# Zero-padding of the expert regions and the loads of the first row tiles in the expert FFN

A Trainium2 kernel in raw Bass, reviewed for correctness before it was run.

## The reference

~~~python
import numpy as np
import jax
import jax.numpy as jnp
def _softmax(x, axis=-1):
    return jax.nn.softmax(x, axis=axis)
def _gelu(x):
    return jax.nn.gelu(x, approximate=True)
def _silu(x):
    return jax.nn.silu(x)
def _sigmoid(x):
    return jax.nn.sigmoid(x)
def _layernorm(x, axis=-1, eps=1e-05):
    m = jnp.mean(x, axis=axis, keepdims=True)
    v = jnp.var(x, axis=axis, keepdims=True)
    return (x - m) / jnp.sqrt(v + eps)
def _scatter_add(tgt, idx, src, axis=0):
    return tgt.at[idx].add(src)
def _segment_sum(src, seg, n):
    return jax.ops.segment_sum(src, seg, n)
kernel_name = 'mk_adj_ffn_d1_adj_r2_adc160'
def setup_inputs(seed: int=0):
    np.random.seed(seed)
    _w = jnp.asarray
    def _rec_inputs():
        import jax
        import jax.numpy as jnp
        _gk = jax.random.key(seed)
        x = -0.0005207 + 1.001 * jax.random.normal(jax.random.fold_in(_gk, 1), (2048, 256), jnp.float32)
        _a = jax.random.bernoulli(jax.random.fold_in(_gk, 2), 0.00390625, (2048, 2048))
        adj = _a.astype(jnp.int32)
        return (x, adj)
    x, adj = _rec_inputs()
    def _L0_gnn_setup():
        import jax, jax.numpy as jnp
        import numpy as np
        HEAD_SIZE = 8
        QK_DIM = 256
        V_DIM = 256
        N = 2048
        ATT_DIM = QK_DIM // HEAD_SIZE
        SCALE = ATT_DIM ** (-0.5)
        NEG_FILL = jnp.float32(-9000000000000000.0)
        key = jax.random.key(seed)
        k1, k2, k3, k4 = jax.random.split(key, 4)
        x1 = jax.random.normal(k1, (N, QK_DIM), dtype=jnp.float32)
        x2 = jax.random.normal(k2, (N, QK_DIM), dtype=jnp.float32)
        v = jax.random.normal(k3, (N, V_DIM), dtype=jnp.float32)
        adj = jax.random.randint(k4, (N, N), 0, 2, dtype=jnp.int32)
        return {'x1': x1, 'x2': x2, 'v': v, 'adj': adj}
    _L0_gnn_all = _L0_gnn_setup()
    _L0_gnn_in = {k: v for k, v in _L0_gnn_all.items() if k in ('x2', 'v')}
    del _L0_gnn_all
    def _L0_ffn_setup():
        import jax, jax.numpy as jnp
        import numpy as np
        TOP_K = 2
        key = jax.random.key(seed)
        ks = jax.random.split(key, 7)
        B, S, D = (4, 2048, 256)
        E, H = (16, 4 * 256)
        s_in = 1.0 / np.sqrt(D)
        s_h = 1.0 / np.sqrt(H)
        return {'x': jax.random.normal(ks[0], (B, S, D), dtype=jnp.float32), 'Wg': jax.random.normal(ks[1], (D, E), dtype=jnp.float32) * s_in, 'bg': jnp.zeros((E,), dtype=jnp.float32), 'W1': jax.random.normal(ks[2], (E, D, H), dtype=jnp.float32) * s_in, 'b1': jnp.zeros((E, H), dtype=jnp.float32), 'W2': jax.random.normal(ks[3], (E, H, D), dtype=jnp.float32) * s_h, 'b2': jnp.zeros((E, D), dtype=jnp.float32)}
    _L0_ffn_all = _L0_ffn_setup()
    _L0_ffn_in = {k: v for k, v in _L0_ffn_all.items() if k in ('Wg', 'bg', 'W1', 'b1', 'W2', 'b2')}
    del _L0_ffn_all
    return {'x': x, 'adj': adj, 'L0_gnn_x2': _L0_gnn_in['x2'], 'L0_gnn_v': _L0_gnn_in['v'], 'L0_ffn_Wg': _L0_ffn_in['Wg'], 'L0_ffn_bg': _L0_ffn_in['bg'], 'L0_ffn_W1': _L0_ffn_in['W1'], 'L0_ffn_b1': _L0_ffn_in['b1'], 'L0_ffn_W2': _L0_ffn_in['W2'], 'L0_ffn_b2': _L0_ffn_in['b2']}
def reference(x, adj, L0_gnn_x2, L0_gnn_v, L0_ffn_Wg, L0_ffn_bg, L0_ffn_W1, L0_ffn_b1, L0_ffn_W2, L0_ffn_b2):
    import jax
    import jax.numpy as jnp
    def _L0_gnn_ref(x1, x2, v, adj):
        import jax, jax.numpy as jnp
        import numpy as np
        HEAD_SIZE = 8
        QK_DIM = 256
        V_DIM = 256
        N = 2048
        ATT_DIM = QK_DIM // HEAD_SIZE
        SCALE = ATT_DIM ** (-0.5)
        NEG_FILL = jnp.float32(-9000000000000000.0)
        n = x1.shape[0]
        q = x1.reshape(n, HEAD_SIZE, -1).transpose(1, 0, 2) * SCALE
        k = x2.reshape(n, HEAD_SIZE, -1).transpose(1, 0, 2)
        vv = v.reshape(n, HEAD_SIZE, -1).transpose(1, 0, 2)
        scores = jnp.einsum('hnd,hmd->hnm', q, k)
        scores = jnp.where(adj > 0, scores, NEG_FILL)
        attn = jax.nn.softmax(scores, axis=-1)
        out = jnp.einsum('hnm,hmd->hnd', attn, vv)
        return out.transpose(1, 0, 2).reshape(n, -1)
    def _L0_ffn_ref(x, Wg, bg, W1, b1, W2, b2):
        import jax, jax.numpy as jnp
        import numpy as np
        TOP_K = 2
        B, S, D = x.shape
        E = W1.shape[0]
        xf = x.reshape(-1, D)
        logits = xf @ Wg + bg
        w, idx = jax.lax.top_k(logits, TOP_K)
        w = jax.nn.softmax(w.astype(jnp.float32), axis=1).astype(x.dtype)
        onehot = jax.nn.one_hot(idx, E, dtype=x.dtype)
        combine = jnp.einsum('tk,tke->te', w, onehot)
        out = jnp.zeros_like(xf)
        for e in range(E):
            h = jax.nn.gelu(xf @ W1[e] + b1[e], approximate=False)
            y = h @ W2[e] + b2[e]
            out = out + combine[:, e:e + 1] * y
        return out.reshape(B, S, D)
    x = x + _L0_gnn_ref(_layernorm(x, axis=-1), L0_gnn_x2, L0_gnn_v, adj)
    x = x + _L0_ffn_ref(_layernorm(x, axis=-1)[None], L0_ffn_Wg, L0_ffn_bg, L0_ffn_W1, L0_ffn_b1, L0_ffn_W2, L0_ffn_b2)[0]
    return x
_drawn_inputs = setup_inputs
def setup_inputs(seed=0):
    import zlib
    import numpy as np
    out = dict(_drawn_inputs(seed))
    spreads = {'L0_ffn_bg': (0.0, 0.1), 'L0_ffn_b1': (0.0, 0.1), 'L0_ffn_b2': (0.0, 0.1)}
    factors = {}
    for name, (base, spread) in spreads.items():
        noise = np.random.default_rng([zlib.crc32(name.encode()), seed]).standard_normal(out[name].shape)
        drawn = base * np.exp(spread * noise) if base else spread * noise
        out[name] = jnp.asarray(drawn.astype(out[name].dtype))
    for name, factor in factors.items():
        out[name] = (out[name] * factor).astype(out[name].dtype)
    return out
~~~

## The kernel before

This version passed the check below.

Parts that the change does not touch are left out, as marked.

~~~python
from contextlib import ExitStack
import concourse.bass as bass
from concourse import mybir
F32, F32R, BF16, I32, U32 = mybir.dt.float32, mybir.dt.float32r, mybir.dt.bfloat16, mybir.dt.int32, mybir.dt.uint32
ALU = mybir.AluOpType
ACT = mybir.ActivationFunctionType
AX = mybir.AxisListType
def attend_and_route(nc, x, adj, x2, v, wg, bg, x1, slots_x, to_zero, routing):
    pick12, pos_all, diff_all, ahead, scattered = routing
    E = wg.shape[1]
    TOPK = 2
    N, D = x.shape
    H = 8
    DH = D // H
    P = 128
    NT = N // P
    KS = 3 * DH
    HALF = N // 2
    BANK = 512
    GRP = N // BANK
    BPG = BANK // P
    BATCH = 4
    SM = 4
    SCALE = DH ** -0.5
    MASKED = 9000000000000000.0
    EPS = 1e-5
# ... lines 27 to 33 left out
    DC = D // P
    REGION = N + P
    zero_parts = to_zero.rearrange("(i c p) d -> i c p d", i=NT, p=P)
    ctx = ExitStack()
    with ctx:
        def sb(name, shape, dt):
            return ctx.enter_context(nc.sbuf_tensor(name, shape, dt))
        def sem(name):
            return ctx.enter_context(nc.semaphore(name))
# ... lines 43 to 93 left out
        s_ps = [ctx.enter_context(nc.psum_tensor(f"s_ps{i}", [P, HALF], F32)) for i in range(2)]
        t_ps = [ctx.enter_context(nc.psum_tensor(f"t_ps{i}", [P, BANK], F32)) for i in range(2)]
        o_ps = ctx.enter_context(nc.psum_tensor("o_ps", [P, BANK], F32))
        a_ps = ctx.enter_context(nc.psum_tensor("a_ps", [P, BANK], F32))
# ... lines 98 to 116 left out
        DVE_GROUPS = [(0,), (0, 2)]
        ACT_GROUPS = [(1, 2, 3), (1, 3)]
# ... lines 119 to 121 left out
        FIRST, MID, LAST, DRAIN = range(4)
        def back(phase, it, h, d):
            if phase == FIRST and h < d or phase == DRAIN and h >= d:
                return None
            return (it, h - d) if h >= d else (it - 1, h - d + H)
        def wait(eng, s, value):
            if not isinstance(value, int) or value > 0:
                eng.wait_ge(s, value)
        def tiles(eng, step):
            step(FIRST, 0)
            step(MID, 1)
            step(MID, 2)
            with eng.Fori(3, NT - 1) as it:
                step(MID, it)
            step(LAST, NT - 1)
            step(DRAIN, NT)
        def to_route(it):
            return None if isinstance(it, int) and it < 2 else it - 2
        ACT_KEYS = (3, 7, 8, 9, 11, 15)
        def keys_of(q):
# ... lines 142 to 177 left out
        def _(pool):
# ... lines 179 to 189 left out
            def split_queries(t):
                wait(pool, xq_in, 16 * t + 16)
                if isinstance(t, int) and t == 0:
                    pool.wait_ge(ln_ready, 1)
                wait(pool, q_split, t)
# ... lines 195 to 217 left out
            NORM, PICK, SLOT = 12, 2, 8
# ... lines 219 to 239 left out
            def pick_experts(r):
                do = chain(r, NORM)
                pool.wait_ge(lg_ready, r + 1)
                if isinstance(r, int) and r == 0:
                    pool.wait_ge(consts_ready, 1)
                pool.sem_inc(pool_waited, 1)
# ... lines 246 to 265 left out
            def tile(phase, it):
                r = to_route(it)
                if phase in (FIRST, MID):
                    wait(pool, mask_done, 2 * it + 2)
                    pool.dma_start(adj_bf[:, :], adj_t[it + 1]).then_inc(adj_in, 16)
                if r is not None:
                    normalise(r)
                if phase in (FIRST, MID):
                    split_queries(it + 1)
                if r is not None:
                    pick_experts(r)
                if phase != FIRST:
# ... lines 278 to 280 left out
                    nc.gpsimd.tensor_tensor(out=x1_sb[:, :], in0=att[:, :], in1=x_res[:, :], op=ALU.add).then_inc(x1_ready, 1)
                if r is not None:
                    scatter(r)
            tiles(pool, tile)
# ... lines 285 to 288 left out
        def _(act):
# ... lines 290 to 313 left out
            def tile(phase, it):
                for h in range(H):
                    if phase in (FIRST, MID, LAST) and h == 1:
                        copy_queries(it, 1)
                    if h == 3 and to_route(it) is not None:
                        copy_rows(to_route(it))
                    two = back(phase, it, h, 2)
                    if two is not None:
                        copy_group(*two, 1)
                    prev = back(phase, it, h, 1)
                    if prev is not None:
                        t, g = prev
                        wait(act, row_ready, H * t + g + 1)
                        buf = scores[:, g % SM, :]
                        nc.scalar.activation(buf, buf, ACT.Exp, bias=row_min[:, 1, g % 4:g % 4 + 1], scale=-1.0,
                                             accum_out=row_sum[:, bass.ds(t * H + g, 1)]).then_inc(exp_done, 1)
                    if two is not None:
                        for grp in ACT_GROUPS[two[1] % 2][1:]:
                            copy_group(*two, grp)
                    if phase in (FIRST, MID) and h == 4:
                        copy_queries(it + 1, 0)
            def copy_rows(r):
# ... lines 336 to 338 left out
            def copy_group(t, g, grp):
                wait(act, t_done, GRP * (H * t + g) + grp + 1)
                if not (isinstance(t, int) and t == 0):
                    act.wait_ge(pv_done, 2 * t - 1 + g // BATCH)
                nc.scalar.copy(probsT[:, g, BPG * grp:BPG * grp + BPG, :],
# ... lines 344 to 347 left out
        def _(dve):
# ... lines 349 to 388 left out
            def slot_free(eng, t, g):
                if not (isinstance(t, int) and t == 0):
                    eng.wait_ge(pv_done, 2 * t - 1 + g // BATCH)
            def find_stats(r, step):
# ... lines 393 to 413 left out
            def find_experts(r, step):
                if step == 0:
                    dve.wait_ge(lg_done, r + 1)
                    wait(dve, picked, r)
                    if isinstance(r, int) and r == 0:
                        dve.wait_ge(wg_in, 32)
                    dve.wait_ge(row_normed, r + 1)
# ... lines 421 to 432 left out
            def route_step_at(it, h, half):
                r = to_route(it)
                if r is None:
                    return
                if h < 3 and 2 * h + half in (0, 1, 2, 4, 5):
                    find_stats(r, 2 * h + half)
                if h in (4, 5):
# ... lines 440 to 444 left out
            def tile(phase, it):
                for h in range(H):
                    u = H * it + h
                    if phase != DRAIN:
                        dve.wait_ge(s_done, 2 * u + 1)
                        dve.wait_ge(mask_done, 2 * it + 1)
                        if back(phase, it, h, SM) is not None:
                            dve.wait_ge(t_done, GRP * (u - SM) + GRP)
                        dve.sem_inc(dve_waited, 1)
                        nc.vector.tensor_tensor_reduce(
                            out=scores[:, h % SM, 0:HALF], in0=s_ps[0][:, :], in1=mask[:, 0:HALF], scale=1.0, scalar=3e38,
                            op0=ALU.add, op1=ALU.min, accum_out=row_min[:, 0, h % 4:h % 4 + 1]).then_inc(first_min, 1)
                    if phase in (FIRST, MID) and h == H - 1:
                        mask_half(it + 1, 0, first_min)
                    prev = back(phase, it, h, 2)
                    if prev is not None:
                        t, g = prev
                        slot_free(dve, t, g)
                        for grp in DVE_GROUPS[g % 2]:
# ... lines 464 to 466 left out
                            nc.vector.tensor_copy(out=probsT[:, g, BPG * grp:BPG * grp + BPG, :],
                                                  in_=t_ps[grp % 2][:, :].rearrange("p (c n) -> p c n", n=P)).then_inc(dve_ev, 1)
                    if phase != FIRST and h == 7:
                        dve.wait_ge(exp_done, H * it)
                        wait(dve, att_ready, it - 1)
# ... lines 472 to 475 left out
                        nc.vector.tensor_tensor(att[:, :].rearrange("p (h d) -> p h d", d=DH),
                                                a_ps[:, 0:D].rearrange("p (h d) -> p h d", d=DH),
                                                r_den[:, :].unsqueeze(2).to_broadcast([P, H, DH]), ALU.mult).then_inc(att_ready, 1)
                        if to_route(it) is not None:
                            copy_ranks(to_route(it))
                    route_step_at(it, h, 0)
                    if phase != DRAIN:
# ... lines 483 to 487 left out
                        nc.vector.tensor_tensor_reduce(
                            out=scores[:, h % SM, HALF:N], in0=s_ps[1][:, :], in1=mask[:, HALF:N], scale=1.0,
                            scalar=row_min[:, 0, h % 4:h % 4 + 1], op0=ALU.add, op1=ALU.min,
                            accum_out=row_min[:, 1, h % 4:h % 4 + 1]).then_inc(row_ready, 1)
                    if phase in (FIRST, MID) and h == H - 1:
                        mask_half(it + 1, 1, row_ready)
                    route_step_at(it, h, 1)
                    if prev is not None:
                        for grp in DVE_GROUPS[g % 2]:
                            if not grp:
                                continue
                            dve.wait_ge(t_done, GRP * (H * t + g) + grp + 1)
                            nc.vector.tensor_copy(out=probsT[:, g, BPG * grp:BPG * grp + BPG, :],
                                                  in_=t_ps[grp % 2][:, :].rearrange("p (c n) -> p c n", n=P)).then_inc(dve_ev, 1)
                    if phase != FIRST and h in (1, 5):
                        b = 2 * it - 2 + h // BATCH
                        dve.wait_ge(pv_done, b + 1)
# ... lines 505 to 513 left out
        def _(pe):
# ... lines 515 to 524 left out
            def transpose_queries(t, half):
                pe.wait_ge(q_split, t + 1)
                pe.wait_ge(hi_done, 2 * t + 2)
                if half == 0:
                    wait(pe, q_ev, 2 * t)
                    if to_route(t - 1) is not None:
                        pe.wait_ge(lg_step, 3 * (t - 3) + 1)
                else:
                    wait(pe, att_ready, t - 1)
                    if to_route(t - 1) is not None:
                        pe.wait_ge(ranks_ready, t - 2)
                    pe.wait_ge(q_ev, 2 * t + 1)
# ... lines 537 to 541 left out
            def score(t, h, half):
                u = H * t + h
                if half == 0:
                    pe.wait_ge(q_ev, 2 * t + 1 + h // BATCH)
                    wait(pe, first_min, u)
                    if isinstance(t, int) and t == 0:
                        keys_copied(pe, NT - 2)
                        keys_copied(pe, NT - 1)
# ... lines 550 to 570 left out
            def value_products(t, half, eighth):
                if eighth == 0:
# ... lines 573 to 575 left out
                    wait(pe, outT_ev, 2 * t + half)
                    if isinstance(t, int) and t == 0:
                        pe.wait_ge(v_in, 16)
                for c in range(eighth * NT // 8, (eighth + 1) * NT // 8):
# ... lines 580 to 594 left out
            def find_logits(r):
                pe.wait_ge(yT_ev, r + 1)
                if isinstance(r, int) and r == 0:
                    pe.wait_ge(wg_in, 32)
                for k in range(DC):
# ... lines 600 to 607 left out
            def transpose_out(phase, t):
                pe.wait_ge(outT_ev, 2 * t + 2)
                pe.wait_ge(q_ev, 2 * NT if phase in (LAST, DRAIN) else 2 * t + 5)
                if to_route(t + 1) is not None:
                    rank(to_route(t + 1))
                for half in range(2):
# ... lines 614 to 618 left out
            def tile(phase, it):
                for h in range(H):
                    ahead = phase in (FIRST, MID) or phase == LAST and h < H - 1
                    nxt = (it, h + 1) if h < H - 1 else (it + 1, 0)
                    prev = back(phase, it, h, 2)
                    if prev is not None:
                        transpose_probs(*prev, 0)
                        transpose_probs(*prev, 1)
                    if ahead:
                        score(*nxt, 0)
                    products = phase == DRAIN and h < 6 or phase == MID or phase == LAST or phase == FIRST and h >= 6
                    t, half = (it, 0) if h >= 6 else (it - 1, 0 if h < 2 else 1)
                    for i in range(2):
                        if products:
                            value_products(t, half, 2 * ((h - 6) % 4) + i)
                        if prev is not None:
                            transpose_probs(*prev, 2 + i)
                    if ahead:
                        score(*nxt, 1)
                    if h == 2 and to_route(it) is not None:
                        transpose_rows(to_route(it), 2 * NT if phase == DRAIN else 2 * it + 2)
                    if h == 3 and to_route(it) is not None:
                        find_logits(to_route(it))
                    if phase in (FIRST, MID) and h == 4:
                        transpose_queries(it + 1, 0)
                    if phase != FIRST and h == 6:
                        transpose_out(phase, it - 1)
                    if phase != DRAIN and h == 0:
                        transpose_queries(it, 1)
            tiles(pe, tile)
# ... lines 649 to 651 left out
def expert_ffn(nc, x1, w1, b1, w2, b2, out, slots_x, slots_y, routing):
    pick12, pos, diff, ahead, scattered = routing
    N, D = x1.shape
    E, _, HID = w1.shape
    P = 128
    NT = N // P
    TOPK = 2
    RES = 4
    DC = D // P
    HC = HID // P
    BANK = 512
    TILES = slots_y.shape[0] // P
    REGION = N + P
    assert TILES >= N * TOPK // P + E - 1 and TILES % 2 == 0 and N // P <= E
    FEWEST = N * TOPK // P // 2
    FEWEST_EARLY = (E - 1) // 2
    W1C, W2C = DC * HID, HC * D
    WC = W1C + W2C
# ... lines 670 to 675 left out
    with ctx:
        def sb(name, shape, dt):
            return ctx.enter_context(nc.sbuf_tensor(name, shape, dt))
        def sem(name):
            return ctx.enter_context(nc.semaphore(name))
# ... lines 681 to 721 left out
        h_ps = ctx.enter_context(nc.psum_tensor("h_ps", [P, HID], F32))
        ht_ps = ctx.enter_context(nc.psum_tensor("ht_ps", [P, HID], F32))
        y_ps = [ctx.enter_context(nc.psum_tensor(f"y_ps{i}", [P, BANK], F32)) for i in range(2)]
        xt_ps = ctx.enter_context(nc.psum_tensor("xt_ps", [P, BANK], F32))
# ... lines 726 to 728 left out
        zeros_ready = sem("zeros_ready")
        ends_ready, first_padded, padded = sem("ends_ready"), sem("first_padded"), sem("padded")
        places_ready = sem("places_ready")
        w1_in, w2_in, b1_in, b2_in = ([sem(f"{n}_in{i}") for i in range(2)] for n in ("w1", "w2", "b1", "b2"))
# ... lines 733 to 736 left out
        sx_in = [sem(f"sx_in{i}") for i in range(2)]
        xt_done, x_hi, x_lo = sem("xt_done"), sem("x_hi"), sem("x_lo")
        h_done, h_biased, gelu_done = sem("h_done"), sem("h_biased"), sem("gelu_done")
        ht_done, h_hi, h_lo = sem("ht_done"), sem("h_hi"), sem("h_lo")
# ... lines 741 to 745 left out
        def wait(eng, s, value):
            if not isinstance(value, int) or value > 0:
                eng.wait_ge(s, value)
        def pairs_of(eng):
            return eng.value_load(n_pairs_i[0:1, 0:1], min_val=0, max_val=TILES // 2 - FEWEST) + FEWEST
        def steps(eng, pair):
            pair(0, 0)
            pair(1, 1)
            pairs = pairs_of(eng)
            with eng.Fori(2, TILES // 2 - 1) as j:
                with eng.If(j < pairs - 1):
                    pair(1, j)
            pairs = pairs_of(eng)
            pair(2, pairs - 1)
            pair(3, pairs)
        def has(phase, i, d):
            if phase == 0:
                return i >= d
            if phase == 2:
                return i - d < 2
            if phase == 3:
                return i - d < 0
            return True
        def expert_of(eng, tile):
            return eng.value_load(tile_expert_i[0:1, bass.ds(tile, 1)], min_val=0, max_val=E - 1)
        SHARED = 10
        def fill_up(eng, e, done):
            end = eng.value_load(region_end_i[0:1, bass.ds(e, 1)], min_val=0, max_val=E * REGION - P)
            eng.dma_start(slots_x[bass.ds(end, P), :], zero_rows).then_inc(done, 16)
        block = ctx.enter_context(nc.Block())
        @block.sync
        def _(sp):
            def later(e):
                return not isinstance(e, int) or e >= 2
            def load_up(e, i):
                if later(e):
                    sp.wait_ge(w1_ready, e - 1)
                sp.dma_start(w_raw[:, i, 0:W1C].rearrange("p (k h) -> p k h", k=DC),
                             w1_p[bass.ds(e, 1)].rearrange("a p k h -> p (a k) h")).then_inc(w1_in[i], 16)
            def load_down(e, i):
                if later(e):
                    sp.wait_ge(w2_ready, e - 1)
                sp.dma_start(w_raw[:, i, W1C:WC], w2_p[bass.ds(e, 1)].rearrange("a p n -> p (a n)")).then_inc(w2_in[i], 16)
            def load_bias(e, i, src, dst, width, used, into):
                if later(e):
                    done = sp.value_load(tile_end_i[0:1, bass.ds(e - 2, 1)], min_val=1, max_val=TILES)
                    sp.wait_ge(used, done)
                sp.dma_start(dst[:, i * width:i * width + width], src[bass.ds(e, 1), :].to_broadcast([P, width])
                             ).then_inc(into[i], 16)
            def load_up_bias(e, i):
                load_bias(e, i, b1, b1_bc, HID, h_biased, b1_in)
            def load_down_bias(e, i):
                load_bias(e, i, b2, b2_bc, D, y_biased, b2_in)
            load_up(0, 0)
            sp.wait_ge(zeros_ready, 1)
            sp.wait_ge(ends_ready, 1)
            fill_up(sp, 0, first_padded)
            load_up_bias(0, 0)
            load_down(0, 0)
            load_down_bias(0, 0)
            load_up(1, 1)
            with sp.Fori(1, SHARED // 2) as j:
                fill_up(sp, 2 * j, padded)
            with sp.Fori(SHARED, E) as e:
                fill_up(sp, e, padded)
            load_up_bias(1, 1)
            load_down(1, 1)
            load_down_bias(1, 1)
            sp.wait_ge(table_ready, 1)
            for i in range(2):
                sp.wait_ge(sx_in[i], 16)
            load_up(2, 0)
            load_up(3, 1)
            load_down(2, 0)
            load_up_bias(2, 0)
            with sp.Fori(2, E // 2) as j:
                for i in range(2):
                    load_up(2 * j + i, i)
                    load_down(2 * j + i - 1, 1 - i)
                    load_up_bias(2 * j + i - 1, 1 - i)
                    load_down_bias(2 * j + i - 2, i)
            load_down(E - 1, 1)
            load_up_bias(E - 1, 1)
            load_down_bias(E - 2, 0)
            load_down_bias(E - 1, 1)
            sp.dma_start(x1_all[:, :, :], x1_p).then_inc(x1_in, 16)
            for t in range(NT):
                sp.wait_ge(res_ready, t + 1)
                sp.dma_start(out_t[t], res[t % RES]).then_inc(stored[t % RES], 16)
            for i in range(RES):
                sp.wait_ge(stored[i], 16 * NT // RES)
        @block.gpsimd
        def _(pool):
            n_c = [0]
            def const(ins):
                n_c[0] += 1
                ins.then_inc(const_step, 1)
                pool.wait_ge(const_step, n_c[0])
            const(nc.gpsimd.memset(ident2[:, :], 0.0))
            nc.gpsimd.affine_select(out=ident2[:, :], in_=ident2[:, :], compare_op=ALU.not_equal, fill=1.0, base=0,
                                    pattern=[[-1, P]], channel_multiplier=1)
            nc.gpsimd.memset(zero_rows, 0.0).then_inc(zeros_ready, 1)
            nc.gpsimd.memset(idle[:, :], 1.0)
            nc.gpsimd.iota(begin_e, pattern=[[REGION, E]], base=0, channel_multiplier=0, allow_small_or_imprecise_dtypes=True)
            nc.gpsimd.iota(iota_j, pattern=[[0, E], [P, NT]], base=0, channel_multiplier=0, allow_small_or_imprecise_dtypes=True)
            nc.gpsimd.iota(tile_iota[:, :, :], pattern=[[1, TILES], [0, E]], base=0, channel_multiplier=0,
                           allow_small_or_imprecise_dtypes=True)
            const(nc.gpsimd.memset(tri, 1.0))
            nc.gpsimd.affine_select(out=tri, in_=tri, compare_op=ALU.is_ge, fill=0.0, base=0,
                                    pattern=[[1, E], [-1, E]], channel_multiplier=0).then_inc(const_ready, 1)
            def split(e, i, j, second):
                at, to, w_in, used, ready = ((0, W1C, w1_in, h_done, w1_ready),
                                             (W1C, WC, w2_in, y_done, w2_ready))[second]
                if not isinstance(e, int) or e >= 2:
                    done = pool.value_load(tile_end_i[0:1, bass.ds(e - 2, 1)], min_val=1, max_val=TILES)
                    pool.wait_ge(used, done)
                pool.wait_ge(w_in[i], 16 * j + 16)
                pool.sem_inc(pool_waited, 1)
                high, low = w_hi[:, i * WC + at:i * WC + to], w_lo[:, i * WC + at:i * WC + to]
                nc.gpsimd.tensor_scalar(high, w_raw[:, i, at:to], 1.0, 0.0, ALU.mult, ALU.add).then_inc(hi_ready[second], 1)
                pool.wait_ge(hi_ready[second], e + 1)
                pool.sem_inc(pool_waited, 1)
                nc.gpsimd.tensor_tensor(out=low, in0=w_raw[:, i, at:to], in1=high.bitcast(F32),
                                        op=ALU.subtract).then_inc(ready, 1)
                see_bias(i, j, second)
            def see_bias(i, j, second):
                pool.wait_ge((b1_in, b2_in)[second][i], 16 * j + 16)
                pool.sem_inc(b_seen[second], 1)
            split(0, 0, 0, False)
            split(0, 0, 0, True)
            split(1, 1, 0, False)
            split(1, 1, 0, True)
            pool.wait_ge(table_ready, 1)
            split(2, 0, 1, False)
            split(3, 1, 1, False)
            split(2, 0, 1, True)
            with pool.Fori(2, E // 2) as j:
                split(2 * j, 0, j, False)
                split(2 * j - 1, 1, j - 1, True)
                split(2 * j + 1, 1, j, False)
                split(2 * j, 0, j, True)
            split(E - 1, 1, E // 2 - 1, True)
            def gather(k):
                for t in range(NT):
                    pool.indirect_dma_start(out=got[k][t], out_offset=None, in_=slots_y[:, :],
                                            in_offset=bass.IndirectOffsetOnAxis(ap=place_of[:, k, t:t + 1], axis=0)
                                            ).then_inc(gathered[t], 16)
            pool.wait_ge(places_ready, 1)
            early = [pool.value_load(early_i[0:1, i:i + 1], min_val=0, max_val=TILES // 2 - FEWEST_EARLY) + FEWEST_EARLY
                     for i in range(2)]
            for i in range(2):
                pool.wait_ge(sy_out[i], 16 * early[i])
            pool.sem_inc(pool_waited, 1)
            gather(0)
            pairs = pairs_of(pool)
            for i in range(2):
                pool.wait_ge(sy_out[i], 16 * pairs)
            pool.sem_inc(pool_waited, 1)
            gather(1)
        @block.scalar
        def _(act):
            act.wait_ge(zeros_ready, 1)
            act.wait_ge(ends_ready, 1)
            fill_up(act, 1, first_padded)
            with act.Fori(1, SHARED // 2) as j:
                fill_up(act, 2 * j + 1, padded)
            nc.scalar.activation(ediff, diff[:, :], ACT.Exp).then_inc(ediff_ready, 1)
            def pair(phase, j):
                for i in range(2):
                    s = 2 * j + i
                    if has(phase, i, 0):
                        if has(phase, i, -2) and not (isinstance(s, int) and s == 0):
                            act.wait_ge(xt_done, s + 1)
                            load_rows(s + 2, i)
                    if has(phase, i, -1):
                        x_high(s + 1, 1 - i)
                    if has(phase, i, 0):
                        act.wait_ge(h_biased, s + 1)
                        nc.scalar.activation(hid[:, i, :], hid[:, i, :], ACT.Gelu).then_inc(gelu_done, 1)
                    if isinstance(s, int) and s == 0:
                        act.wait_ge(xt_done, 1)
                        act.wait_ge(padded, 16 * (E - 2))
                        load_rows(2, 0)
                    if has(phase, i, 1):
                        act.wait_ge(ht_done, s)
                        wait(act, y_done, s - 2)
                        nc.scalar.copy(hT_hi[:, 1 - i, :], ht_ps[:, :]).then_inc(h_hi, 1)
                    if has(phase, i, 2):
                        act.wait_ge(y_biased, s - 1)
                        act.dma_start(sy_t[s - 2], y_sb[:, i, :]).then_inc(sy_out[i], 16)
            def load_rows(t, i):
                row = act.value_load(tile_row_i[0:1, bass.ds(t, 1)], min_val=0, max_val=E * REGION - P)
                act.dma_start(x_in_sb[:, i, :], slots_x[bass.ds(row, P), :]).then_inc(sx_in[i], 16)
            def x_high(t, i):
                act.wait_ge(xt_done, t + 1)
                wait(act, h_done, t - 1)
                nc.scalar.copy(xT_hi[:, i, :], xt_ps[:, 0:DC * P]).then_inc(x_hi, 1)
            act.wait_ge(table_ready, 1)
            act.wait_ge(first_padded, 32)
            act.wait_ge(scattered, 16 * TOPK * NT)
            for i in range(2):
                load_rows(i, i)
            x_high(0, 0)
            steps(act, pair)
        @block.vector
        def _(dve):
            n = [0]
            def do(ins):
                n[0] += 1
                ins.then_inc(step, 1)
                dve.wait_ge(step, n[0])
            tt, ts, red = nc.vector.tensor_tensor, nc.vector.tensor_scalar, nc.vector.tensor_reduce
            def over_tiles(v, tiles):
                return v.unsqueeze(1).to_broadcast([P, tiles, E])
            nc.vector.tensor_copy(region_end_i[:, :], ahead[0:1, :]).then_inc(ends_ready, 1)
            dve.wait_ge(const_ready, 1)
            do(tt(count_e, ahead[:, :], begin_e, ALU.subtract))
            do(tt(tmp, count_e.unsqueeze(2).to_broadcast([P, E, NT]), iota_j, ALU.is_gt))
            do(red(out=tiles_e, in_=tmp, axis=AX.X, op=ALU.add))
            do(ts(tiles_e, tiles_e, 1.0, None, ALU.max))
            do(tt(tmp, tri, tiles_e.unsqueeze(1).to_broadcast([P, E, E]), ALU.mult))
            do(red(out=end_e, in_=tmp, axis=AX.X, op=ALU.add))
            do(tt(ended[:, :, :], end_e[0:1].unsqueeze(1).to_broadcast([1, TILES, E]), tile_iota[:, :, :], ALU.is_le))
            do(red(out=tile_expert[:, :], in_=ended[:, :, :], axis=AX.X, op=ALU.add))
            do(tt(ended[:, :, :], ended[:, :, :], tiles_e[0:1].unsqueeze(1).to_broadcast([1, TILES, E]), ALU.mult))
            do(red(out=tiles_before[:, :], in_=ended[:, :, :], axis=AX.X, op=ALU.add))
            do(tt(tiles_before[:, :], tile_iota[:, :, 0], tiles_before[:, :], ALU.subtract))
            do(ts(tiles_before[:, :], tiles_before[:, :], 0.0, float(NT - 1), ALU.max, ALU.min))
            do(ts(tile_expert[:, :], tile_expert[:, :], float(E - 1), None, ALU.min))
            do(ts(tile_row[:, :], tile_expert[:, :], float(REGION // P), None, ALU.mult))
            do(tt(tile_row[:, :], tile_row[:, :], tiles_before[:, :], ALU.add))
            do(ts(tile_row_i[:, :], tile_row[:, :], float(P), None, ALU.mult))
            do(nc.vector.tensor_copy(tile_end_i[:, :], end_e[0:1]))
            do(tt(over_pairs[:, :], tile_iota[:, 0:TILES:2, 0], end_e[0:1, E - 1:E].to_broadcast([1, TILES // 2]), ALU.is_lt))
            do(red(out=n_pairs[:, :], in_=over_pairs[:, :], axis=AX.X, op=ALU.add))
            do(ts(n_pairs_i[:, :], n_pairs[:, :], float(FEWEST), None, ALU.subtract))
            nc.vector.tensor_copy(tile_expert_i[:, :], tile_expert[:, :]).then_inc(table_ready, 1)
            do(tt(base_e, end_e, tiles_e, ALU.subtract))
            do(nc.vector.scalar_tensor_tensor(out=base_e, in0=base_e, scalar=float(P), in1=begin_e, op0=ALU.mult, op1=ALU.subtract))
            do(tt(pos[:, :, :], pos[:, :, :], over_tiles(base_e, NT), ALU.add))
            do(tt(at12, pick12[:, :, :, :], pos[:, :, :].unsqueeze(1).to_broadcast([P, TOPK, NT, E]), ALU.mult))
            do(red(out=place_fp[:, :, :], in_=at12, axis=AX.X, op=ALU.add))
            for k, op in enumerate((ALU.min, ALU.max)):
                do(tt(place_of[:, k, :], place_fp[:, 0, :], place_fp[:, 1, :], op))
            for i in range(2):
                do(tt(over_pairs[:, :], tile_iota[:, i:TILES:2, 0], end_e[0:1, E - 2:E - 1].to_broadcast([1, TILES // 2]), ALU.is_lt))
                do(red(out=early_fp[:, i:i + 1], in_=over_pairs[:, :], axis=AX.X, op=ALU.add))
            ts(early_i[:, :], early_fp[:, :], float(FEWEST_EARLY), None, ALU.subtract).then_inc(places_ready, 1)
            def x_low(t, i):
# ... lines 995 to 997 left out
            def pair(phase, j):
                for i in range(2):
                    s = 2 * j + i
                    if has(phase, i, 0):
                        e = expert_of(dve, s)
                        dve.wait_ge(b_seen[0], e + 1)
                        dve.wait_ge(h_done, s + 1)
                        wait(dve, ht_done, s - 1)
                        tt(hid[:, i, :], h_ps[:, :], b1_bc[:, bass.ds((e % 2) * HID, HID)], ALU.add).then_inc(h_biased, 1)
                    if has(phase, i, -1):
                        x_low(s + 1, 1 - i)
                    if has(phase, i, 1):
                        dve.wait_ge(h_hi, s)
                        wait(dve, y_done, s - 2)
                        tt(hT_lo[:, 1 - i, :], ht_ps[:, :], hT_hi[:, 1 - i, :].bitcast(F32), ALU.subtract).then_inc(h_lo, 1)
                    if has(phase, i, 2):
                        e = expert_of(dve, s - 2)
                        dve.wait_ge(b_seen[1], e + 1)
# ... lines 1016 to 1041 left out
        def _(pe):
            pe.wait_ge(const_ready, 1)
            def keep_warm(rounds):
                with pe.Fori(0, rounds):
                    for i in range(8):
                        nc.tensor.matmul(y_ps[0][:, 0:P], idle[:, :], idle[:, :], start=True, stop=True)
            pe.wait_ge(table_ready, 1)
            keep_warm(4)
            def transpose_rows(t, i, j):
                pe.wait_ge(sx_in[i], 16 * j + 16)
                wait(pe, x_lo, t)
                for k in range(DC):
                    last = nc.tensor.transpose(xt_ps[:, k * P:k * P + P], x_in_sb[:, i, k * P:k * P + P], ident2[:, :])
                last.then_inc(xt_done, 1)
            def up(t, i):
                e = expert_of(pe, t)
# ... lines 1058 to 1074 left out
            def down(t, i):
# ... lines 1076 to 1080 left out
                for c in range(HC):
                    for n_, (x, w) in enumerate(((hT_hi, w_hi), (hT_hi, w_lo), (hT_lo, w_hi))):
                        last = nc.tensor.matmul(y_ps[i][:, 0:D], x[:, i, c * P:c * P + P], w[:, bass.ds(base + c * D, D)],
                                                start=c == 0 and n_ == 0, stop=c == HC - 1 and n_ == 2)
                last.then_inc(y_done, 1)
            def pair(phase, j):
                for i in range(2):
                    s = 2 * j + i
                    if has(phase, i, 0):
                        up(s, i)
                    if has(phase, i, -1):
                        transpose_rows(s + 1, 1 - i, j + i)
                    if has(phase, i, 1):
                        transpose_hidden(s - 1, 1 - i)
                    if has(phase, i, 2):
                        down(s - 2, i)
            transpose_rows(0, 0, 0)
            steps(pe, pair)
def layer(nc, x, adj, x2, v, wg, bg, w1, b1, w2, b2, out):
    P = 128
    N, D = x.shape
    E = w1.shape[0]
    tiles = -(-(N * 2 // P + E - 1) // (N // P)) * (N // P)
    x1 = nc.dram_tensor("x1", [N, D], F32).ap()
    slots_x = nc.dram_tensor("slots_x", [E * (N + P), D], F32).ap()
    slots_y = nc.dram_tensor("slots_y", [tiles * P, D], F32).ap()
    with nc.sbuf_tensor("pick12", [P, 2, N // P, E], F32) as pick12, nc.sbuf_tensor("pos_all", [P, N // P, E], F32) as pos_all, \
            nc.sbuf_tensor("diff_all", [P, N // P], F32) as diff_all, nc.sbuf_tensor("ahead", [P, E], F32) as ahead, \
            nc.semaphore("scattered") as scattered:
# ... lines 1110 to 1112 left out
_INS = ["x", "adj", "L0_gnn_x2", "L0_gnn_v", "L0_ffn_Wg", "L0_ffn_bg", "L0_ffn_W1", "L0_ffn_b1", "L0_ffn_W2", "L0_ffn_b2"]
def kernel(**inputs):
    import numpy as _np
    import concourse.bacc as _bacc
    from concourse import mybir as _mybir
    from concourse.bass_utils import run_bass_kernel_spmd as _run
    nc = _bacc.Bacc("TRN2", target_bir_lowering=False, num_devices=1)
    arrays, args = {}, []
    for name in _INS:
        a = _np.ascontiguousarray(inputs[name])
        arrays[f"in_{name}"] = a
        args.append(nc.dram_tensor(f"in_{name}", a.shape, _mybir.dt.from_np(a.dtype), kind="ExternalInput").ap())
    out = nc.dram_tensor("out", inputs["x"].shape, _mybir.dt.float32, kind="ExternalOutput").ap()
# ... lines 1126 to 1128 left out
~~~

## The change

Each expert's rows in `slots_x` are followed by 128 zero rows, written by `fill_up`, so that a partly filled tile reads defined data. The change pads experts 0 to 3 first, on their own semaphore, and lets tiles 0 to 3 be loaded as soon as those four pads and the scatter have landed. The wait for the other twelve pads moves from the first step to just before tile 4 is loaded. Tile 2's load then needs no special case and is issued ahead of the first Gelu, so it overlaps with compute.

~~~diff
--- before.py
+++ after.py
@@ -799,13 +799,14 @@
             load_up(0, 0)
             sp.wait_ge(zeros_ready, 1)
             sp.wait_ge(ends_ready, 1)
             fill_up(sp, 0, first_padded)
+            fill_up(sp, 2, first_padded)
             load_up_bias(0, 0)
             load_down(0, 0)
             load_down_bias(0, 0)
             load_up(1, 1)
-            with sp.Fori(1, SHARED // 2) as j:
+            with sp.Fori(2, SHARED // 2) as j:
                 fill_up(sp, 2 * j, padded)
             with sp.Fori(SHARED, E) as e:
                 fill_up(sp, e, padded)
             load_up_bias(1, 1)
@@ -906,27 +907,26 @@
         def _(act):
             act.wait_ge(zeros_ready, 1)
             act.wait_ge(ends_ready, 1)
             fill_up(act, 1, first_padded)
-            with act.Fori(1, SHARED // 2) as j:
+            fill_up(act, 3, first_padded)
+            with act.Fori(2, SHARED // 2) as j:
                 fill_up(act, 2 * j + 1, padded)
             nc.scalar.activation(ediff, diff[:, :], ACT.Exp).then_inc(ediff_ready, 1)
             def pair(phase, j):
                 for i in range(2):
                     s = 2 * j + i
                     if has(phase, i, 0):
-                        if has(phase, i, -2) and not (isinstance(s, int) and s == 0):
+                        if has(phase, i, -2):
+                            if isinstance(s, int) and s == 2:
+                                act.wait_ge(padded, 16 * (E - 4))
                             act.wait_ge(xt_done, s + 1)
                             load_rows(s + 2, i)
                     if has(phase, i, -1):
                         x_high(s + 1, 1 - i)
                     if has(phase, i, 0):
                         act.wait_ge(h_biased, s + 1)
                         nc.scalar.activation(hid[:, i, :], hid[:, i, :], ACT.Gelu).then_inc(gelu_done, 1)
-                    if isinstance(s, int) and s == 0:
-                        act.wait_ge(xt_done, 1)
-                        act.wait_ge(padded, 16 * (E - 2))
-                        load_rows(2, 0)
                     if has(phase, i, 1):
                         act.wait_ge(ht_done, s)
                         wait(act, y_done, s - 2)
                         nc.scalar.copy(hT_hi[:, 1 - i, :], ht_ps[:, :]).then_inc(h_hi, 1)
@@ -940,9 +940,9 @@
                 act.wait_ge(xt_done, t + 1)
                 wait(act, h_done, t - 1)
                 nc.scalar.copy(xT_hi[:, i, :], xt_ps[:, 0:DC * P]).then_inc(x_hi, 1)
             act.wait_ge(table_ready, 1)
-            act.wait_ge(first_padded, 32)
+            act.wait_ge(first_padded, 16 * 4)
             act.wait_ge(scattered, 16 * TOPK * NT)
             for i in range(2):
                 load_rows(i, i)
             x_high(0, 0)
~~~

## The check

The check is the build for the chip, then a run in the instruction-level simulator with its race detector on. The run must end, and the outputs must be finite and agree with the reference within bounds. The ways it can end:

A. it passes
B. a data race: two accesses to the same memory (SBUF, PSUM or DRAM) that nothing orders, a PSUM bank conflict among them
C. a semaphore race: a wait that different increments can meet, or an increment or clear that is not ordered with a wait and can change what the wait sees
D. deadlock or hang: instructions wait on each other for ever, whether the build finds the cycle, the simulator stops, or the run times out
E. NaN or inf turns up in an output or on the way
F. wrong values: finite, but they differ from the reference by more than the check allows
G. a read of memory that was never written or still holds another tile's data, or an access out of bounds
H. the build refuses the kernel: no space, an operand or instruction that the hardware rules do not allow, or a check of the builder such as low-precision accumulation
I. the chip stops the program with an error

## The review, before the run

**Which pads tiles 0 to 3 need.** `ts(tiles_e, tiles_e, 1.0, None, ALU.max)` gives every expert at least one tile. `tri` makes `end_e` an inclusive running sum, so `end_e[e] >= e + 1`. `tile_expert` counts the experts with `end_e <= t`, so tile t belongs to an expert no higher than t, and tiles 2 and 3 stay within experts 0 to 3. A tile reads at most `max(1, ceil(count/P))*P` rows of its region. The scatter and the 128 pad rows cover these, including the count-zero case. ACT waits for both before the first load: `act.wait_ge(first_padded, 16 * 4)` and `act.wait_ge(scattered, 16 * TOPK * NT)`.

**Counts.**
- `first_padded`: SP pads experts 0 and 2, ACT pads 1 and 3. That is 4 × 16 = 64, and the wait is for 64.
- `padded`: SP `Fori(2, 5)` pads 4, 6, 8 and `Fori(10, 16)` pads 10 to 15. ACT `Fori(2, 5)` pads 5, 7, 9. That is 3 + 6 + 3 = 12, or 192, and `16 * (E - 4)` is 192.
- No expert is padded twice or missed.
- The Trainium skill's DMA page warns that an intermediate count on a shared semaphore does not tell which transfer landed. Both waits ask for the full total, so that does not apply.

**Is the moved wait reached?** `pair(1, 1)` is called with a Python integer, so `s == 2` holds once, at i = 0. `has(1, 0, -2)` is true there. The wait precedes `load_rows(4, 0)`, and every later load follows in ACT order.

**Deadlock.** SP issues all its pads before its first wait that depends on ACT, `sp.wait_ge(sx_in[i], 16)`. ACT issues its own before the pair steps. In step 0, ACT waits `xt_done >= 1`, which `x_high(0, 0)` already required, so the earlier `load_rows(2, 0)` adds no cycle.

**`x_in_sb` reuse.** Tile 2 overwrites half 0 after `xt_done >= 1`, carried by the last transpose of tile 0. Tile 3 overwrites half 1 after `xt_done >= 2`. This is the pattern the loop already used. Tile 2's load starts only after PE saw `sx_in[0] >= 16`, so two loads never share one `sx_in` count in flight.

**DRAM overlap.** Loads of tiles 0 to 3 may run beside pads 4 to 15. Each pad lies in `[begin + count, begin + count + P)`, inside its own `REGION = N + P`, so no bytes meet. The earlier version already ran tiles 0 and 1 beside pads 2 to 15 and passed.

**Least trusted place: the lifetime of `zero_rows`.** It is used without slicing, so it may be a view of another buffer whose declaration is not shown. The old wait at step 0 also ordered all pad reads before the first `hT_hi[:, 0]`, `hT_lo[:, 0]` and `y_sb[:, 0]` writes. Now ACT writes `hT_hi[:, 0]` at s = 1, before the `padded` wait. `down(0)` is not ordered after that wait either. If `zero_rows` lay in `hT_hi[:, 0]` or `hT_lo[:, 0]` there would be a race.

A view into a buffer used only at the end (`x1_all`) stays safe, because those writes follow many tiles loaded after the wait. `hid` is an unlikely home: the old version wrote it before or beside the `padded` wait and passed. Scratch space or a late buffer is the more natural place, but no shown line closes this.

**Other users of `padded`.** The only shown wait on it is ACT's, and it is updated. An unshown wait for the old 224 would hang.

**Numerics and build.** No arithmetic, shape, dtype or PSUM use changes. One more `value_load` on each of SP and ACT matches existing code.

Chances: A 86%, B 6%, C 2%, D 2%, E 0.5%, F 1%, G 1.5%, H 0.5%, I 0.5%.

Forecast: A.

## The result

The version passed the check.

## Which parts matter

Each of these was run through the same check:

- the change without its part at lines 917 to 917 (from `if has(phase, i, -2) and not (isinstance(s, int) and s == 0):`) of the kernel before: deadlocked ("DeadlockException: Deadlock detected! / simulate(): machine quiescent with 5 timeline(s) still parked — deadlock: /   core 0 I-4878: parked on SemWait { wait: SyncWait { sync_type: semaphore, id: 193, ant_name: Some("h_biased"), wait_mode: sem_ge_reg, wait_value: None, wait_reg: Some("SP_tmp_load_tile_end_i_4868") }, receive_overhead_ns: 0 }")
- the change without its part at lines 925 to 928 (from `if isinstance(s, int) and s == 0:`) of the kernel before: deadlocked ("DeadlockException: Deadlock detected! / simulate(): machine quiescent with 5 timeline(s) still parked — deadlock: /   core 0 I-4878: parked on SemWait { wait: SyncWait { sync_type: semaphore, id: 193, ant_name: Some("h_biased"), wait_mode: sem_ge_reg, wait_value: None, wait_reg: Some("SP_tmp_load_tile_end_i_4868") }, receive_overhead_ns: 0 }")
- the change without its part at lines 944 to 944 (from `act.wait_ge(first_padded, 32)`) of the kernel before: failed with a semaphore race ("SemaphoreRace: Activation (I-5501) waits for semaphore $169 first_padded >= 32, which can be met by Activation (I-5454) (incremented it to 16), SP (I-4785) (incremented it to 32) and also by Activation (I-5468) (incremented it to 48), SP (I-4799) (incremented it to 64): on hardware the wait may pass after either.")

## Why

**Counts on the pad semaphores.** `first_padded` gets experts 0 and 2 from SP and 1 and 3 from ACT, which is 4 × 16 = 64, and ACT waits for `16 * 4`. `padded` gets 4, 6, 8 and 10 to 15 from SP and 5, 7, 9 from ACT, which is 12 × 16 = 192 = `16 * (E - 4)`. Both waits ask for the full total, so no subset of pads can meet them.

The run that kept `act.wait_ge(first_padded, 32)` shows the slip: any two of the four pads reach 32. The tool reported a semaphore race, naming increments to 16 and 32 and others to 48 and 64.

**The old block at s = 0.** The run that kept it deadlocked. In code order, ACT in `pair(0, 0)` issues the first Gelu and then reaches `act.wait_ge(padded, 16 * (E - 2))`, which is 224. Only 192 ever arrives, so ACT stops there. The tool names a parked wait on `h_biased` whose value comes from `tile_end_i`. That is one of SP's bias loads, whose increments depend on a pipeline that needs ACT.

**The condition on the early load.** The run that kept `not (isinstance(s, int) and s == 0)` also deadlocked, because with the old block gone nothing loads tile 2. By the code, PE's `pair(0, 0)` reaches `transpose_rows(2, 0, 1)` at i = 1, which waits for `sx_in[0] >= 32`. ACT in its `pair(0, 0)` loads tile 3 and then waits in `x_high(2, 0)` for `xt_done >= 3`, which that transpose would give. The next load on `sx_in[0]` is `load_rows(4, 0)`, which stands after ACT's wait. The tool text names only the SP wait, so this chain is read from the code. The same run also drops the `padded` wait before tile 4, but it stops before that could show.

**Why four pads are enough for tiles 0 to 3.** `ts(tiles_e, tiles_e, 1.0, None, ALU.max)` gives each expert at least one tile, so `end_e[e] >= e + 1` and tile t belongs to an expert no higher than t. The wait on `scattered` covers the real rows. Tile 4 is the first that can belong to expert 4, and the wait under `s == 2` stands just before `load_rows(4, 0)`. Waiting for fewer pads on their own semaphore is not run.

**The wait for the rest can be met.** SP's nine of the twelve pads follow only `zeros_ready` and `ends_ready`, since its loads of experts 0 and 1 skip the `later(e)` waits. ACT issues its share before any step.

**Reuse of `x_in_sb`.** Tile 2 goes into half 0 only after `xt_done >= 1`, carried by the last transpose of tile 0. PE had by then seen `sx_in[0] >= 16`, so tile 0 and tile 2 are never both in flight on that semaphore.

**Pads beside loads.** Each pad lies inside its own `REGION = N + P` rows. Pads 4 to 15 therefore cannot touch rows that tiles 0 to 3 read.

**Not settled.** The storage behind `zero_rows` is not printed. The pass shows no conflict with it, but the line that ensures this cannot be quoted. The changed `Fori(2, SHARED // 2)` starts were not run alone. Left at 1 beside the added `fill_up` calls, they would pad experts 2 and 3 twice and bring `padded` to 224 against a wait for 192.

## On a chip

The pass does not show whether the earlier load of tile 2 saves time on a chip; nothing shown times it. That the pads land before the loads that need them should carry over, because both waits ask for the full total and the Trainium skill's page on DMA says that only a full count means all the data has landed.

## The review in hindsight

The forecast was right. The deciding step was the count: "That is 4 × 16 = 64, and the wait is for 64" and "192, and `16 * (E - 4)` is 192". Two of the runs with a part left out bear it out: a wait of 32 is a semaphore race, and a wait of 224 never ends, as the review said of "An unshown wait for the old 224".

The bound `end_e[e] >= e + 1` closed the question of which pads the first tiles need, from the code rather than from the drawn data. The `x_in_sb` step also checked that two loads never share one `sx_in` count, which an earlier load could have broken.

The review put its doubt on `zero_rows`, whose storage is not printed. It kept the chance of a race at 6%, and said that no shown line closes it. The run found no such race.

## What to carry to other kernels

When work moves from one semaphore to another, recount every increment on both and every wait on both: here a wait left too low was a semaphore race and one left too high was a deadlock. When a special case is folded into a general path, check that the load is issued exactly once, since removing one half without the other left a tile unloaded and the engines stuck. If several DMAs in flight together share a semaphore, wait for the sum of all of them, because a smaller count does not say which have landed.
